# Pacing the indirect row scatters into rows0 and rows1 on the GpSimd queue

A Trainium2 kernel in raw Bass, reviewed for correctness before it was run.

## The reference

~~~python
import numpy as np
import jax
import jax.numpy as jnp
def _softmax(x, axis=-1):
    return jax.nn.softmax(x, axis=axis)
def _gelu(x):
    return jax.nn.gelu(x, approximate=True)
def _silu(x):
    return jax.nn.silu(x)
def _sigmoid(x):
    return jax.nn.sigmoid(x)
def _layernorm(x, axis=-1, eps=1e-05):
    m = jnp.mean(x, axis=axis, keepdims=True)
    v = jnp.var(x, axis=axis, keepdims=True)
    return (x - m) / jnp.sqrt(v + eps)
def _scatter_add(tgt, idx, src, axis=0):
    return tgt.at[idx].add(src)
def _segment_sum(src, seg, n):
    return jax.ops.segment_sum(src, seg, n)
kernel_name = 'mk_adaln_ffn_d2_seqx_r8_b8562f'
def setup_inputs(seed: int=0):
    np.random.seed(seed)
    _w = jnp.asarray
    def _rec_inputs():
        import jax
        import jax.numpy as jnp
        _rk = jax.random.key(seed)
        x = -7.109e-05 + 0.9999 * jax.random.normal(jax.random.fold_in(_rk, 1), (128, 32, 128), jnp.float32)
        _lenS = 32 - jax.random.randint(jax.random.fold_in(_rk, 7), (128,), 0, max(1, 32 // 4) + 1, jnp.int32)
        _lenS2 = 32 - jax.random.randint(jax.random.fold_in(_rk, 8), (128,), 0, max(1, 32 // 4) + 1, jnp.int32)
        itok_B_0_15 = jax.random.randint(jax.random.fold_in(_rk, 11), (128,), 0, 16, jnp.int32)
        itok_B_0_8 = jax.random.randint(jax.random.fold_in(_rk, 12), (128,), 0, 9, jnp.int32)
        return (x, itok_B_0_15, itok_B_0_8)
    x, itok_B_0_15, itok_B_0_8 = _rec_inputs()
    def _L0_cond_setup():
        import jax, jax.numpy as jnp
        import numpy as np
        B, N, C_IN, C_OUT, S = (64, 128, 128, 128, 16)
        key = jax.random.key(seed)
        kx, ks, kw, kb = jax.random.split(key, 4)
        scale = 1.0 / np.sqrt(C_IN)
        x = jax.random.normal(kx, (B, N, C_IN), dtype=jnp.float32)
        subjects = jax.random.randint(ks, (B,), 0, S, dtype=jnp.int64)
        weights = jax.random.normal(kw, (S, C_IN, C_OUT), dtype=jnp.float32) * scale
        b = jax.random.normal(kb, (S, C_OUT), dtype=jnp.float32) * scale
        return {'x': x, 'subjects': subjects, 'weights': weights, 'b': b}
    _L0_cond_all = _L0_cond_setup()
    _L0_cond_in = {k: v for k, v in _L0_cond_all.items() if k in ('weights', 'b')}
    del _L0_cond_all
    def _L0_ffn_setup():
        import jax, jax.numpy as jnp
        import numpy as np
        E = 16
        H = 128
        F = 256
        TOP_K = 1
        B, S = (2, 128)
        key = jax.random.key(seed)
        ks = jax.random.split(key, 7)
        s = 0.02
        return {'hidden_states': jax.random.normal(ks[0], (B, S, H), jnp.float32), 'w_router': jax.random.normal(ks[1], (E, H), jnp.float32) * s, 'gate_up_proj': jax.random.normal(ks[2], (E, H, 2 * F), jnp.float32) * s, 'down_proj': jax.random.normal(ks[3], (E, F, H), jnp.float32) * s, 'w_gate': jax.random.normal(ks[4], (F, H), jnp.float32) * s, 'w_up': jax.random.normal(ks[5], (F, H), jnp.float32) * s, 'w_down': jax.random.normal(ks[6], (H, F), jnp.float32) * s}
    _L0_ffn_all = _L0_ffn_setup()
    _L0_ffn_in = {k: v for k, v in _L0_ffn_all.items() if k in ('w_router', 'gate_up_proj', 'down_proj', 'w_gate', 'w_up', 'w_down')}
    del _L0_ffn_all
    def _L1_cond_setup():
        import jax, jax.numpy as jnp
        import numpy as np
        LN_EPS = 1e-05
        key = jax.random.key(seed)
        ks = jax.random.split(key, 8)
        B, S, H, A, L = (32, 256, 128, 32, 10)
        return {'hidden_states': jax.random.normal(ks[0], (B, S, H), dtype=jnp.float32), 'language_ids': jax.random.randint(ks[1], (B,), 0, L, dtype=jnp.int64), 'W1': jax.random.normal(ks[2], (L, H, A), dtype=jnp.float32) * (1.0 / np.sqrt(H)), 'b1': jnp.zeros((L, A), dtype=jnp.float32), 'W2': jax.random.normal(ks[3], (L, A, H), dtype=jnp.float32) * (1.0 / np.sqrt(A)), 'b2': jnp.zeros((L, H), dtype=jnp.float32), 'gamma': jnp.ones((L, H), dtype=jnp.float32), 'beta': jnp.zeros((L, H), dtype=jnp.float32)}
    _L1_cond_all = _L1_cond_setup()
    _L1_cond_in = {k: v for k, v in _L1_cond_all.items() if k in ('W1', 'b1', 'W2', 'b2', 'gamma', 'beta')}
    del _L1_cond_all
    def _L1_ffn_setup():
        import math
        import jax, jax.numpy as jnp
        import numpy as np
        H = 128
        F = 512
        E = 8
        TOP_K = 2
        CAP_FACTOR = 1.25
        MIN_CAP = 4
        SHARED_SCALE = 0.1
        def _top2_gating(logits, capacity):
            N, nE = logits.shape
            gates = jax.nn.softmax(logits, axis=-1)
            idx1 = jnp.argmax(gates, axis=-1)
            mask1 = jax.nn.one_hot(idx1, nE, dtype=gates.dtype)
            idx2 = jnp.argmax(gates * (1.0 - mask1), axis=-1)
            mask2 = jax.nn.one_hot(idx2, nE, dtype=gates.dtype)
            pos1 = jnp.cumsum(mask1, axis=0) - mask1
            mask1 = mask1 * (pos1 < capacity)
            pos2 = jnp.cumsum(mask2, axis=0) - mask2 + jnp.sum(mask1, axis=0, keepdims=True)
            mask2 = mask2 * (pos2 < capacity)
            g1 = jnp.sum(gates * mask1, axis=-1)
            g2 = jnp.sum(gates * mask2, axis=-1)
            denom = jnp.maximum(g1 + g2, jnp.finfo(gates.dtype).eps)
            g1, g2 = (g1 / denom, g2 / denom)
            loc1 = jnp.sum(pos1 * mask1, axis=-1).astype(jnp.int32)
            loc2 = jnp.sum(pos2 * mask2, axis=-1).astype(jnp.int32)
            oh1 = jax.nn.one_hot(loc1, capacity, dtype=gates.dtype)
            oh2 = jax.nn.one_hot(loc2, capacity, dtype=gates.dtype)
            combine = (g1[:, None] * mask1)[:, :, None] * oh1[:, None, :] + (g2[:, None] * mask2)[:, :, None] * oh2[:, None, :]
            dispatch = (combine > 0).astype(gates.dtype)
            return (combine, dispatch)
        key = jax.random.key(seed)
        ks = jax.random.split(key, 10)
        s_h = 1.0 / math.sqrt(H)
        s_f = 1.0 / math.sqrt(F)
        return {'hidden_states': jax.random.normal(ks[0], (2, 256, H), jnp.float32), 'router_w': jax.random.uniform(ks[1], (H, E), jnp.float32, -s_h, s_h), 'w1': jax.random.uniform(ks[2], (E, H, F), jnp.float32, -s_h, s_h), 'b1': jax.random.uniform(ks[3], (E, F), jnp.float32, -s_h, s_h), 'w2': jax.random.uniform(ks[4], (E, F, H), jnp.float32, -s_f, s_f), 'b2': jax.random.uniform(ks[5], (E, H), jnp.float32, -s_f, s_f), 'sw1': jax.random.uniform(ks[6], (H, F), jnp.float32, -s_h, s_h), 'sb1': jax.random.uniform(ks[7], (F,), jnp.float32, -s_h, s_h), 'sw2': jax.random.uniform(ks[8], (F, H), jnp.float32, -s_f, s_f), 'sb2': jax.random.uniform(ks[9], (H,), jnp.float32, -s_f, s_f)}
    _L1_ffn_all = _L1_ffn_setup()
    _L1_ffn_in = {k: v for k, v in _L1_ffn_all.items() if k in ('router_w', 'w1', 'b1', 'w2', 'b2', 'sw1', 'sb1', 'sw2', 'sb2')}
    del _L1_ffn_all
    return {'x': x, 'itok_B_0_15': itok_B_0_15, 'itok_B_0_8': itok_B_0_8, 'L0_cond_weights': _L0_cond_in['weights'], 'L0_cond_b': _L0_cond_in['b'], 'L0_ffn_w_router': _L0_ffn_in['w_router'], 'L0_ffn_gate_up_proj': _L0_ffn_in['gate_up_proj'], 'L0_ffn_down_proj': _L0_ffn_in['down_proj'], 'L0_ffn_w_gate': _L0_ffn_in['w_gate'], 'L0_ffn_w_up': _L0_ffn_in['w_up'], 'L0_ffn_w_down': _L0_ffn_in['w_down'], 'L1_cond_W1': _L1_cond_in['W1'], 'L1_cond_b1': _L1_cond_in['b1'], 'L1_cond_W2': _L1_cond_in['W2'], 'L1_cond_b2': _L1_cond_in['b2'], 'L1_cond_gamma': _L1_cond_in['gamma'], 'L1_cond_beta': _L1_cond_in['beta'], 'L1_ffn_router_w': _L1_ffn_in['router_w'], 'L1_ffn_w1': _L1_ffn_in['w1'], 'L1_ffn_b1': _L1_ffn_in['b1'], 'L1_ffn_w2': _L1_ffn_in['w2'], 'L1_ffn_b2': _L1_ffn_in['b2'], 'L1_ffn_sw1': _L1_ffn_in['sw1'], 'L1_ffn_sb1': _L1_ffn_in['sb1'], 'L1_ffn_sw2': _L1_ffn_in['sw2'], 'L1_ffn_sb2': _L1_ffn_in['sb2']}
def reference(x, itok_B_0_15, itok_B_0_8, L0_cond_weights, L0_cond_b, L0_ffn_w_router, L0_ffn_gate_up_proj, L0_ffn_down_proj, L0_ffn_w_gate, L0_ffn_w_up, L0_ffn_w_down, L1_cond_W1, L1_cond_b1, L1_cond_W2, L1_cond_b2, L1_cond_gamma, L1_cond_beta, L1_ffn_router_w, L1_ffn_w1, L1_ffn_b1, L1_ffn_w2, L1_ffn_b2, L1_ffn_sw1, L1_ffn_sb1, L1_ffn_sw2, L1_ffn_sb2):
    import jax
    import jax.numpy as jnp
    def _L0_cond_ref(x, subjects, weights, b):
        import jax, jax.numpy as jnp
        import numpy as np
        B, N, C_IN, C_OUT, S = (64, 128, 128, 128, 16)
        w = weights[subjects]
        out = jnp.einsum('bnc,bcd->bnd', x, w)
        out = out + b[subjects][:, None, :]
        return out
    def _L0_ffn_ref(hidden_states, w_router, gate_up_proj, down_proj, w_gate, w_up, w_down):
        import jax, jax.numpy as jnp
        import numpy as np
        E = 16
        H = 128
        F = 256
        TOP_K = 1
        B, S = (2, 128)
        b, s, h = hidden_states.shape
        x = hidden_states.reshape(-1, h)
        logits = x @ w_router.T
        _, top_idx = jax.lax.top_k(logits, TOP_K)
        mask = jax.nn.one_hot(top_idx, E, dtype=logits.dtype).sum(axis=1)
        scores = jax.nn.sigmoid(logits) * mask
        masked_inputs = scores.T[:, :, None] * x[None, :, :]
        gate_up = jnp.einsum('eth,ehf->etf', masked_inputs, gate_up_proj)
        gate, up = jnp.split(gate_up, 2, axis=-1)
        expert_out = jnp.einsum('etf,efh->eth', up * jax.nn.silu(gate), down_proj)
        shared = jax.nn.silu(x @ w_gate.T) * (x @ w_up.T) @ w_down.T
        out = shared + expert_out.sum(axis=0)
        return out.reshape(b, s, h)
    def _L1_cond_ref(hidden_states, language_ids, W1, b1, W2, b2, gamma, beta):
        import jax, jax.numpy as jnp
        import numpy as np
        LN_EPS = 1e-05
        w1 = W1[language_ids]
        w2 = W2[language_ids]
        h = jnp.einsum('bsh,bha->bsa', hidden_states, w1) + b1[language_ids][:, None, :]
        h = jax.nn.relu(h)
        adapted = jnp.einsum('bsa,bah->bsh', h, w2) + b2[language_ids][:, None, :]
        x = hidden_states + adapted
        mean = jnp.mean(x, axis=-1, keepdims=True)
        var = jnp.mean(jnp.square(x - mean), axis=-1, keepdims=True)
        normed = (x - mean) * jax.lax.rsqrt(var + LN_EPS)
        return normed * gamma[language_ids][:, None, :] + beta[language_ids][:, None, :]
    def _L1_ffn_ref(hidden_states, router_w, w1, b1, w2, b2, sw1, sb1, sw2, sb2):
        import math
        import jax, jax.numpy as jnp
        import numpy as np
        H = 128
        F = 512
        E = 8
        TOP_K = 2
        CAP_FACTOR = 1.25
        MIN_CAP = 4
        SHARED_SCALE = 0.1
        def _top2_gating(logits, capacity):
            N, nE = logits.shape
            gates = jax.nn.softmax(logits, axis=-1)
            idx1 = jnp.argmax(gates, axis=-1)
            mask1 = jax.nn.one_hot(idx1, nE, dtype=gates.dtype)
            idx2 = jnp.argmax(gates * (1.0 - mask1), axis=-1)
            mask2 = jax.nn.one_hot(idx2, nE, dtype=gates.dtype)
            pos1 = jnp.cumsum(mask1, axis=0) - mask1
            mask1 = mask1 * (pos1 < capacity)
            pos2 = jnp.cumsum(mask2, axis=0) - mask2 + jnp.sum(mask1, axis=0, keepdims=True)
            mask2 = mask2 * (pos2 < capacity)
            g1 = jnp.sum(gates * mask1, axis=-1)
            g2 = jnp.sum(gates * mask2, axis=-1)
            denom = jnp.maximum(g1 + g2, jnp.finfo(gates.dtype).eps)
            g1, g2 = (g1 / denom, g2 / denom)
            loc1 = jnp.sum(pos1 * mask1, axis=-1).astype(jnp.int32)
            loc2 = jnp.sum(pos2 * mask2, axis=-1).astype(jnp.int32)
            oh1 = jax.nn.one_hot(loc1, capacity, dtype=gates.dtype)
            oh2 = jax.nn.one_hot(loc2, capacity, dtype=gates.dtype)
            combine = (g1[:, None] * mask1)[:, :, None] * oh1[:, None, :] + (g2[:, None] * mask2)[:, :, None] * oh2[:, None, :]
            dispatch = (combine > 0).astype(gates.dtype)
            return (combine, dispatch)
        B, S, h = hidden_states.shape
        x = hidden_states.reshape(-1, h)
        N = x.shape[0]
        capacity = min(max(MIN_CAP, math.ceil(TOP_K * CAP_FACTOR * N / E)), N)
        logits = x @ router_w
        combine, dispatch = _top2_gating(logits, capacity)
        expert_in = jnp.einsum('nec,nh->ech', dispatch, x)
        hmid = jax.nn.silu(jnp.einsum('ech,ehf->ecf', expert_in, w1) + b1[:, None, :])
        expert_out = jnp.einsum('ecf,efh->ech', hmid, w2) + b2[:, None, :]
        y = jnp.einsum('nec,ech->nh', combine, expert_out)
        shared = jax.nn.silu(x @ sw1 + sb1) @ sw2 + sb2
        out = y + SHARED_SCALE * shared
        return out.reshape(B, S, h)
    x = x + _L0_ffn_ref(_L0_cond_ref(x, itok_B_0_15, L0_cond_weights, L0_cond_b), L0_ffn_w_router, L0_ffn_gate_up_proj, L0_ffn_down_proj, L0_ffn_w_gate, L0_ffn_w_up, L0_ffn_w_down)
    x = x + _L1_ffn_ref(_L1_cond_ref(x, itok_B_0_8, L1_cond_W1, L1_cond_b1, L1_cond_W2, L1_cond_b2, L1_cond_gamma, L1_cond_beta), L1_ffn_router_w, L1_ffn_w1, L1_ffn_b1, L1_ffn_w2, L1_ffn_b2, L1_ffn_sw1, L1_ffn_sb1, L1_ffn_sw2, L1_ffn_sb2)
    return x
_drawn_inputs = setup_inputs
def setup_inputs(seed=0):
    import zlib
    import numpy as np
    out = dict(_drawn_inputs(seed))
    spreads = {'L1_cond_b1': (0.0, 2.0),
     'L1_cond_b2': (0.0, 2.0),
     'L1_cond_gamma': (1.0, 0.6),
     'L1_cond_beta': (0.0, 0.8)}
    factors = {'L0_cond_weights': 4.116,
     'L0_cond_b': 8.0,
     'L0_ffn_w_router': 8.0,
     'L0_ffn_gate_up_proj': 8.0,
     'L0_ffn_down_proj': 8.0,
     'L0_ffn_w_gate': 4.247,
     'L0_ffn_w_up': 4.282,
     'L0_ffn_w_down': 4.589,
     'L1_ffn_b1': 36.024,
     'L1_ffn_b2': 195.52,
     'L1_ffn_sw1': 24.592,
     'L1_ffn_sb1': 64.0,
     'L1_ffn_sw2': 23.552,
     'L1_ffn_sb2': 200.0,
     'L1_cond_W1': 8.0,
     'L1_cond_W2': 8.0,
     'L1_ffn_router_w': 8.0,
     'L1_ffn_w1': 8.0,
     'L1_ffn_w2': 8.0}
    for name, (base, spread) in spreads.items():
        noise = np.random.default_rng([zlib.crc32(name.encode()), seed]).standard_normal(out[name].shape)
        drawn = base * np.exp(spread * noise) if base else spread * noise
        out[name] = jnp.asarray(drawn.astype(out[name].dtype))
    for name, factor in factors.items():
        out[name] = (out[name] * factor).astype(out[name].dtype)
    return out
~~~

## The kernel before

This version passed the check below.

Parts that the change does not touch are left out, as marked.

~~~python
import concourse.bass as bass
from concourse import mybir
from contextlib import ExitStack
def adaln_moe_two_layers(
    nc: bass.Bass,
    x: bass.AP,
    subj: bass.AP,
    lang: bass.AP,
    c0_w: bass.AP,
    c0_b: bass.AP,
    f0_router: bass.AP,
    f0_gate_up: bass.AP,
    f0_down: bass.AP,
    f0_sh_gate: bass.AP,
    f0_sh_up: bass.AP,
    f0_sh_down: bass.AP,
    c1_w1: bass.AP,
    c1_b1: bass.AP,
    c1_w2: bass.AP,
    c1_b2: bass.AP,
    c1_gamma: bass.AP,
    c1_beta: bass.AP,
# ... lines 23 to 32 left out
):
# ... lines 34 to 37 left out
    ALU = mybir.AluOpType
    ACT = mybir.ActivationFunctionType
    AX = mybir.AxisListType
    ds = bass.ds
    P = 128
    T, H = x.shape
    B = subj.shape[1]
    S = T // B
    NSUB = c0_w.shape[0]
# ... lines 47 to 49 left out
    NLANG = c1_b2.shape[0]
    A = c1_w1.shape[1] // NLANG
    E1, _, F1 = f1_w1.shape
    C1 = F1 // P
    TOP_K = 2
    CAP = min(max(4, -(-TOP_K * 5 * T // (4 * E1))), T)
    SHARED_SCALE = 0.1
    LN_EPS = 1e-5
    BIG = 2.0 ** 120
    TINY = 1.1920929e-07
    FLOOR = -87.0
    NT = T // P
    G = 4
    NG = NT // G
    GB = G * P // S
    GP = G * P
    QB = P // S
    NLATE = 2
    NBLK = NT + E0 - 1
    NBLKP = -(-NBLK // 4) * 4
    U = 2
    UP = U * P
    GPE = CAP // UP
    NQ = E1 * GPE
    ROW = H + 2
    FAR = 65536
    DROP = 16384
    HID = NLANG * A
    NCH = -(-HID // P)
    TAIL = HID - (NCH - 1) * P
    LASTK = TAIL + NLANG
    KROWS = [P] * (NCH - 1) + [LASTK]
    assert CAP % UP == 0 and TAIL % 32 == 0 and NG % 2 == 0 and E1 % 2 == 0 and GPE % 2 == 1
    rows0 = nc.dram_tensor("rows0", (NBLKP * P, ROW), fp32).ap()
    back0 = nc.dram_tensor("back0", (T, H), fp32).ap()
    rows1 = nc.dram_tensor("rows1", (E1 * CAP, ROW), fp32).ap()
    back1 = nc.dram_tensor("back1", (TOP_K * T, H), fp32).ap()
    back1b = nc.dram_tensor("back1b", (T, H), fp32).ap()
# ... lines 88 to 95 left out
    with ctx:
        def sb(name, shape, dt=fp32):
            return ctx.enter_context(nc.sbuf_tensor(name, shape, dt))
        def sem(name):
            return ctx.enter_context(nc.semaphore(name))
# ... lines 101 to 103 left out
        with ExitStack() as layer0:
            def sb0(name, shape, dt=fp32):
                return layer0.enter_context(nc.sbuf_tensor(name, shape, dt))
# ... lines 107 to 109 left out
            with nc.sbuf_tensor("w_raw", [P, E0 * F0x2], fp32) as w_raw:
# ... lines 111 to 126 left out
        NX = GPE
# ... lines 128 to 182 left out
        RT = NT // 4
        assert RT % G == 0
        W = NT * E0
# ... lines 186 to 195 left out
        NR = NT // RT
        KQ = E0 * RT
# ... lines 198 to 228 left out
        PS = [ctx.enter_context(nc.psum_tensor(f"PS{i}", [P, 512], fp32)) for i in range(8)]
# ... lines 230 to 263 left out
        scored = sem("scored")
        sc0 = [sem(f"sc0_{k}") for k in range(2)]
        rk0 = sem("rk0")
        bx_rows = sem("bx_rows")
# ... lines 268 to 311 left out
        codes1 = sem("codes1")
        sc1 = [[sem(f"sc1_{k}{h}") for h in range(2)] for k in range(2)]
        s_sp = sem("s_sp")
        s_gu = sem("s_gu")
        s_sl = sem("s_sl")
        s_dn = sem("s_dn")
        s_ac = sem("s_ac")
        gx_ld = [sem(f"gx_ld{k}") for k in range(NX)]
        gy_st = [sem(f"gy_st{k}") for k in range(2)]
        w_ld = [sem(f"w_ld{k}") for k in range(2)]
        wb_ld = [sem(f"wb_ld{k}") for k in range(2)]
        q_xt = sem("q_xt")
        q_xc = sem("q_xc")
        q_xl = sem("q_xl")
        w_sp = sem("w_sp")
        q_gu = sem("q_gu")
        q_sl = sem("q_sl")
        q_dn = sem("q_dn")
        q_oc = sem("q_oc")
        q_ix = sem("q_ix")
        fy_ld = [sem(f"fy_ld{g}") for g in range(NG)]
        zeroB = sem("zeroB")
        f_sc = sem("f_sc")
        f_sb = sem("f_sb")
        f_k0 = sem("f_k0")
        f_ac = sem("f_ac")
        o_st = sem("o_st")
        pool_turn = sem("pool_turn")
        block = ctx.enter_context(nc.Block())
        mm = nc.tensor.matmul
        def at(ap, i):
            return ap[i] if isinstance(i, int) else ap[ds(i, 1)].squeeze(0)
        def residual(ops, eng, n):
            eng.wait_ge(y0_ld[n % 4], 16 * (n // 4 + 1))
            a = acc[:, n * G:(n + 1) * G, :]
            ops.tensor_tensor(a, a, y0g[n % 4][:, :, :], ALU.add).then_inc(x1_done, 1)
        round_tiles = [RT] * (NT // RT - 2) + [G] * (2 * RT // G)
        first_tiles = [sum(round_tiles[:r]) for r in range(len(round_tiles))]
        NR1 = len(round_tiles)
        last_groups = [(i0 + n) // G - 1 for i0, n in zip(first_tiles, round_tiles)]
        assert RT == 2 * G and NG == 8
        def round_of(a, r):
            i0 = first_tiles[r]
            quarter = a[:, i0 // RT * RT * E1:(i0 // RT + 1) * RT * E1].rearrange("p (e i) -> p e i", i=RT)
            return quarter[:, :, i0 % RT:i0 % RT + round_tiles[r]]
        def split_rounds(n):
            return range(max(n - 3, 0) * (E0 // 2) // (NG - 2), max(n - 2, 0) * (E0 // 2) // (NG - 2))
        def tile(buf, i):
            return buf[:, i * P:(i + 1) * P]
        @block.sync
        def _(sp):
            sp.dma_start(acc[:, 0:G, :], x_g[0]).then_inc(x_ld[0], 16)
            sp.dma_start(w0off[:, :], subj).then_inc(ld_small, 16)
            sp.dma_start(acc[:, G:2 * G, :], x_g[1]).then_inc(x_ld[1], 16)
            sp.dma_start(subjI[:, :], subj.partition_broadcast(NSUB)).then_inc(ld_tab, 16)
            sp.dma_start(langI[:, :], lang.partition_broadcast(NLANG)).then_inc(ld_tab, 16)
            for dst, src in ((c0bs[:, :], c0_b), (gam[:, :], c1_gamma), (bet[:, :], c1_beta),
                             (rt0[:, :], f0_router), (rt1[:, :], f1_router)):
                sp.dma_start(dst, src).then_inc(ld_tab, 16)
            for g in range(2, NG):
                sp.dma_start(acc[:, g * G:(g + 1) * G, :], x_g[g]).then_inc(x_ld[g], 16)
            sp.wait_ge(poolk, 3)
            zw = ROW * 4
            for r in range(0, NBLKP * P, P * 4):
                sp.dma_start(rows0[r:r + P * 4, :].rearrange("(p a) r -> p (a r)", p=P),
                             zrow[:, 0:zw]).then_inc(zero0, 16)
            sp.dma_start(shg[:, :], f0_sh_gate).then_inc(ld_sh0, 16)
            sp.dma_start(shu[:, :], f0_sh_up).then_inc(ld_sh0, 16)
            sp.dma_start(shd[:, :, :], f0_sh_down.rearrange("(c p) h -> p c h", p=P)).then_inc(ld_sh0, 16)
            for r in range(E0 // 2):
                sp.dma_start(w_raw[:, r * 2 * F0x2:(r + 1) * 2 * F0x2].rearrange("p (e f) -> p e f", e=2),
                             f0_gate_up[2 * r:2 * r + 2].rearrange("e p f -> p e f")).then_inc(g_ld[r], 16)
            sp.dma_start(w_dn[:, :].rearrange("p (e c h) -> p e c h", e=E0, c=C0),
                         f0_down.rearrange("e (c p) h -> p e c h", p=P)).then_inc(ld_dn, 16)
            for r in range(0, E1 * CAP, P * 4):
                sp.dma_start(rows1[r:r + P * 4, :].rearrange("(p a) r -> p (a r)", p=P),
                             zrow[:, 0:zw]).then_inc(zero1, 16)
            for r in range(0, TOP_K * T, P * 8):
                sp.dma_start(back1[r:r + P * 8, :].rearrange("(p a) h -> p (a h)", p=P),
                             zrow[:, 0:8 * H]).then_inc(zero1, 16)
            sp.wait_ge(dve_ready, 1)
            sp.dma_start(a_w1[:, 0:HID], c1_w1).then_inc(ld_l1, 16)
            for c in range(NCH - 1):
                sp.dma_start(a_w2[:, c, :], c1_w2[c * P:(c + 1) * P, :]).then_inc(ld_l1, 16)
                sp.dma_start(a_b1[:, c:c + 1], c1_b1[c * P:(c + 1) * P, :]).then_inc(ld_l1, 16)
            c = NCH - 1
            sp.dma_start(a_w2[0:TAIL, c, :], c1_w2[c * P:HID, :]).then_inc(ld_l1, 16)
            sp.dma_start(a_w2[TAIL:LASTK, c, :], c1_b2).then_inc(ld_l1, 16)
            sp.dma_start(a_b1[0:TAIL, c:c + 1], c1_b1[c * P:HID, :]).then_inc(ld_l1, 16)
            sp.dma_start(sw1[:, :], f1_sh_w1).then_inc(ld_l1, 16)
            sp.dma_start(sw2[:, :, :], f1_sh_w2.rearrange("(c p) h -> p c h", p=P)).then_inc(ld_l1, 16)
            sp.dma_start(sb1[:, :], f1_sh_b1).then_inc(ld_l1, 16)
            sp.dma_start(sb2[:, :], f1_sh_b2.partition_broadcast(P)).then_inc(ld_l1, 16)
            def load_block(j, s, first=False):
                if not first:
                    sp.wait_ge(e_ac, j - 3)
                sp.dma_start(blk_x[s][:, :], at(rows0_b, j)).then_inc(bx_ld[s], 16)
            for k in range(2):
                sp.wait_ge(sc0[k], 16 * (NT // 2))
            for j in range(4):
                load_block(j, j, first=True)
            with sp.Fori(0, NBLKP // 4 - 1) as it:
                for s in range(4):
                    load_block(it * 4 + (4 + s), s)
            for s in range(4):
                sp.wait_ge(by_st[s], 16 * (NBLKP // 4))
            for g in range(NG):
                if g >= 4:
                    sp.wait_ge(x1_done, g - 3)
                sp.dma_start(y0g[g % 4][:, :, :], back0_g[g]).then_inc(y0_ld[g % 4], 16)
            for r in range(0, T, P * 8):
                sp.dma_start(back1b[r:r + P * 8, :].rearrange("(p a) h -> p (a h)", p=P),
                             zrow[:, 0:8 * H]).then_inc(zeroB, 16)
            def load_weights(e, k, split=None):
                if split is not None:
                    sp.wait_ge(w_sp, split)
                sp.dma_start(w1r[k][:, :], at(f1_w1, e)).then_inc(w_ld[k], 16)
            def load_rest(e, k, free_at=None):
                if free_at is not None:
                    sp.wait_ge(q_oc, free_at)
                sp.dma_start(w2r[k][:, :, :], at(f1_w2, e).rearrange("(c p) h -> p c h", p=P)).then_inc(wb_ld[k], 16)
                sp.dma_start(b1r[k][:, :], at(f1_b1, e)).then_inc(wb_ld[k], 16)
                sp.dma_start(b2r[k][:, :], f1_b2[ds(e, 1), :].partition_broadcast(P)).then_inc(wb_ld[k], 16)
            def load_group(m, k, first=False):
                if not first:
                    sp.wait_ge(q_xt, m - (NX - 1))
                    sp.wait_ge(q_ix, m - (NX - 1))
                sp.dma_start(grp_x[k][:, :, :], at(rows1_q, m)).then_inc(gx_ld[k], 16)
            for e in range(2):
                load_weights(e, e)
                load_rest(e, e)
            for k in range(TOP_K):
                for h in range(2):
                    sp.wait_ge(sc1[k][h], 16 * (NT // 2))
            for m in range(NX):
                load_group(m, m, first=True)
            with sp.Fori(0, E1 // 2 - 1) as it:
                for u in range(2 * GPE):
                    load_group(it * (2 * GPE) + (NX + u), u % NX)
                    if u == 0:
                        load_weights(it * 2 + 2, 0, it * 4 + 2)
                    if u == GPE:
                        load_rest(it * 2 + 2, 0, it * (2 * GPE) + GPE)
                        load_weights(it * 2 + 3, 1, it * 4 + 4)
                    if u == 2 * GPE - 1:
                        load_rest(it * 2 + 3, 1, it * (2 * GPE) + 2 * GPE)
            for m in range(NX + (E1 // 2 - 1) * 2 * GPE, NQ):
                load_group(m, m % NX)
            for k in range(2):
                sp.wait_ge(gy_st[k], 16 * U * ((NQ - GPE + 1 - k) // 2))
            for g in range(NG):
                for k in range(TOP_K):
                    sp.dma_start(back[k][g][:, :, :], back1_g[k, g]).then_inc(fy_ld[g], 16)
            for k in range(2):
                sp.wait_ge(gy_st[k], 16 * U * (NQ // 2))
            sp.wait_ge(w_sp, 2 * E1)
            sp.wait_ge(b_nt, NG)
            for g in range(NG):
                sp.wait_ge(fy_ld[g], 16 * TOP_K)
                sp.dma_start(lastY[g], back1b_g[g]).then_inc(fy_ld[g], 16)
            for g in range(NG):
                sp.wait_ge(f_ac, g + 1)
                sp.dma_start(out_g[g], acc[:, g * G:(g + 1) * G, :]).then_inc(o_st, 16)
            sp.wait_ge(o_st, 16 * NG)
        @block.gpsimd
        def _(pool):
            gp = nc.gpsimd
            gp.memset(ident[:, :], 0.0).then_inc(poolk, 1)
            pool.wait_ge(poolk, 1)
            gp.affine_select(out=ident[:, :], in_=ident[:, :], compare_op=ALU.not_equal, fill=1.0,
                             base=0, pattern=[[-1, P]], channel_multiplier=1).then_inc(poolk, 1)
            gp.memset(zrow[:, :], 0.0).then_inc(poolk, 1)
            gp.memset(tri[:, :], -1.0).then_inc(poolk, 1)
            gp.memset(ones_b[:, :], 1.0).then_inc(poolk, 1)
            gp.memset(rst1[:, :], 1.0).then_inc(poolk, 1)
            gp.memset(rstL[:, :], 1.0).then_inc(poolk, 1)
            pool.wait_ge(poolk, 7)
            gp.affine_select(out=tri[:, :], in_=tri[:, :], compare_op=ALU.is_ge, fill=0.0,
                             base=0, pattern=[[-1, P]], channel_multiplier=1).then_inc(poolk, 1)
            gp.memset(rst1[:, :].rearrange("p (e i) -> p e i", i=RT)[:, :, 0:1], 0.0).then_inc(poolk, 1)
            gp.memset(rstL[:, :].rearrange("p (e i) -> p e i", i=NT)[:, :, 0:1], 0.0).then_inc(poolk, 1)
            gp.iota(rowI[:, :], pattern=[[1, 1]], base=0, channel_multiplier=1).then_inc(poolk, 1)
            gp.iota(codes[:, :], pattern=[[-P, NT]], base=FAR, channel_multiplier=-1,
                    allow_small_or_imprecise_dtypes=True).then_inc(poolk, 1)
            gp.iota(revE[:, :], pattern=[[-1, E0]], base=E0, channel_multiplier=0,
                    allow_small_or_imprecise_dtypes=True).then_inc(poolk, 1)
            gp.iota(baseE[:, :], pattern=[[CAP, E1]], base=-DROP, channel_multiplier=0,
                    allow_small_or_imprecise_dtypes=True).then_inc(poolk, 1)
            gp.iota(colL[:, 0:HID], pattern=[[1, NLANG], [0, A]], base=0, channel_multiplier=0,
                    allow_small_or_imprecise_dtypes=True).then_inc(poolk, 1)
            gp.iota(colL[:, HID:NCH * P], pattern=[[1, NCH * P - HID]], base=0, channel_multiplier=0,
                    allow_small_or_imprecise_dtypes=True).then_inc(poolk, 1)
            gp.memset(ones_f[:, :], 1.0).then_inc(poolk, 1)
            gp.memset(epsc[:, :], LN_EPS).then_inc(poolk, 1)
            pool.wait_ge(poolk, 18)
            gp.tensor_copy(disp[:, :, H:H + 1], codes[:, :].unsqueeze(2)).then_inc(codes0, 1)
            pool.wait_ge(zero0, 16 * (NBLKP // 4))
            pool.wait_ge(codes0, 1)
            for t in range(NT):
                if t % RT == 0:
                    pool.wait_ge(slots0, t // RT + 1)
                    pool.wait_ge(scored, t // RT + 1)
                    pool.wait_ge(tok_done, (t + RT) // G)
                gp.indirect_dma_start(rows0, bass.IndirectOffsetOnAxis(ap=slot[:, 0, t:t + 1], axis=0),
                                      disp[:, t, :], None, bounds_check=NBLKP * P - 1,
                                      oob_is_err=False).then_inc(sc0[t // G % 2], 16)
            last_token = pool.to_reg(T - 1)
            with pool.Fori(0, NBLKP // 8) as it:
                for c in range(8):
                    s = c % 4
                    pool.wait_ge(e_oc, it * 8 + (c + 1))
                    pool.sem_inc(pool_turn)
                    gp.indirect_dma_start(back0, bass.IndirectOffsetOnAxis(ap=blk_i[c][:, 0:1], axis=0),
                                          blk_y[s][:, :], None, bounds_check=last_token,
                                          oob_is_err=False).then_inc(by_st[s], 16)
            pool.wait_ge(acc0, NG - NLATE)
            pool.wait_ge(x1_done, 2)
            for n in range(2, NG):
                pool.wait_ge(acc0, n + 1)
                residual(gp, pool, n)
            pool.wait_ge(zero1, 16 * (E1 * CAP // (4 * P) + TOP_K * T // (8 * P)))
            HT = NT // 2
            for k in range(TOP_K):
                for t in range(NT):
                    if k == 0 and t in first_tiles:
                        r = first_tiles.index(t)
                        pool.wait_ge(slots1, r + 1)
                        pool.wait_ge(b_tk, (t + round_tiles[r]) // G)
                    if k == 1 and t == 0:
                        pool.wait_ge(slots1, NR1 + 1)
                    gp.indirect_dma_start(rows1, bass.IndirectOffsetOnAxis(ap=slot[:, k, t:t + 1], axis=0),
                                          disp[:, t, :], None, bounds_check=E1 * CAP - 1,
                                          oob_is_err=False).then_inc(sc1[k][t // HT], 16)
                    if (k, t) in ((0, NT - 8), (1, HT - 8)):
                        h = k
                        pool.wait_ge(sc1[0][h], 16 * HT)
                        half = slice(h * HT, (h + 1) * HT)
                        gp.tensor_scalar(disp[:, half, H:H + 1], codes[:, half].unsqueeze(2), float(-T), None,
                                         ALU.add).then_inc(codes1, 1)
                        pool.wait_ge(codes1, h + 1)
            last_row = pool.to_reg(TOP_K * T - 1)
            def scatter(q, v, back, last):
                k = v % 2
                pool.wait_ge(q_oc, q + 1)
                pool.sem_inc(pool_turn)
                for u in range(U):
                    gp.indirect_dma_start(back, bass.IndirectOffsetOnAxis(ap=grp_i[v % NX][:, u:u + 1], axis=0),
                                          grp_y[k][:, u, :], None, bounds_check=last,
                                          oob_is_err=False).then_inc(gy_st[k], 16)
            with pool.Fori(0, E1 // 2 - 1) as it:
                for v in range(2 * GPE):
                    scatter(it * (2 * GPE) + v, v, back1, last_row)
            pool.wait_ge(zeroB, 16 * (T // (8 * P)))
            for q in range(NQ - 2 * GPE, NQ):
                if q < NQ - GPE:
                    scatter(q, q, back1, last_row)
                else:
                    scatter(q, q, back1b, last_token)
        @block.scalar
        def _(eng):
            sc = nc.scalar
            def cp(dst, src):
                return sc.activation(dst, src, ACT.Copy)
            eng.dma_start(c0w[:, :].rearrange("p (s h) -> p s h", s=NSUB),
                          c0_w.rearrange("s p h -> p s h")).then_inc(ld_c0w, 16)
            eng.preload_act_table(ACT.Sigmoid)
            def copy_x(n):
                eng.wait_ge(pe_xt, n + 1)
                cp(xT[n % 2][:, :], PS[0][:, :]).then_inc(xT_done, 1)
            def sigmoid(r):
                eng.wait_ge(mx0, r + 1)
                sc.activation(disp[:, r * RT:(r + 1) * RT, H + 1], m1[:, r * RT:(r + 1) * RT],
                              ACT.Sigmoid).then_inc(scored, 1)
            copy_x(0)
            for n in range(NG + 1):
                if n < NG:
                    if n + 1 < NG:
                        copy_x(n + 1)
                    if n >= 3 and n % 2 == 1:
                        sigmoid((n - 3) // 2)
                    for b in range(QB):
                        eng.wait_ge(pe_c, QB * n + b + 1)
                        cp(condS[b * S:(b + 1) * S, :, :],
                           PS[1 + b][0:S, :].rearrange("p (i h) -> p i h", h=H)).then_inc(condA, 1)
                if n >= 1:
                    eng.wait_ge(pe_tok, n)
                    cp(disp[:, (n - 1) * G:n * G, 0:H],
                       PS[7][:, :].rearrange("p (i h) -> p i h", h=H)).then_inc(tok_done, 1)
                    for r in split_rounds(n):
                        eng.wait_ge(g_ld[r], 16)
                        for e in (2 * r, 2 * r + 1):
                            cp(w_guh[:, e * F0x2:(e + 1) * F0x2],
                               w_raw[:, e * F0x2:(e + 1) * F0x2]).then_inc(g_hi, 1)
            sigmoid(NR - 1)
            eng.preload_act_table(ACT.Silu)
            def shared0_silu(n):
                for c in range(C0):
                    eng.wait_ge(pe_gu, 2 * C0 * n + 2 * c + 1)
                    if n >= 1:
                        eng.wait_ge(act_done, C0 * (n - 1) + c + 1)
                    sc.activation(sil[:, c, :], PS[2 * c][:, :], ACT.Silu).then_inc(sil_done, 1)
            for n in range(NG - NLATE):
                shared0_silu(n)
            def copy_xT(j, k):
                eng.wait_ge(e_xt, j + 1)
                cp(blk_xh[k][:, :], PS[5 + k][:, 0:P]).then_inc(e_xc, 1)
            def silu(j, k, s):
                eng.wait_ge(e_gu, j + 1)
                sc.activation(blk_s[k][:, :], PS[k][:, 0:F0], ACT.Silu,
                              scale=blk_x[s][:, H + 1:H + 2]).then_inc(e_sl, 1)
            def copy_aT(j, k):
                eng.wait_ge(e_ta, j + 1)
                cp(blk_aT[k][:, :], PS[2 + k][:, 0:F0]).then_inc(e_at, 1)
            def act_stage(j, k, s, first=False, last=False):
                if not last:
                    copy_xT(j + 1, 1 - k)
                silu(j, k, s)
                if not first:
                    copy_aT(j - 1, 1 - k)
            copy_xT(0, 0)
            for j in range(4):
                act_stage(j, j % 2, j % 4, first=j == 0)
            with eng.Fori(0, NBLKP // 4 - 2) as it:
                for s in range(4):
                    act_stage(it * 4 + (4 + s), s % 2, s)
            for j in range(NBLKP - 4, NBLKP):
                act_stage(j, j % 2, j % 4, last=j == NBLKP - 1)
            copy_aT(NBLKP - 1, (NBLKP - 1) % 2)
            for n in range(NG - NLATE, NG):
                shared0_silu(n)
            eng.wait_ge(ld_l1, 16 * (2 * (NCH - 1) + 8))
            def copy_x1(n):
                eng.wait_ge(b_xt, n + 1)
                cp(xh[n % 2][:, :], PS[0][:, :]).then_inc(b_xc, 1)
            def copy_rows(m):
                eng.wait_ge(b_bt, m + 1)
                cp(disp[:, m * G:(m + 1) * G, 0:H],
                   PS[6][:, :].rearrange("p (i h) -> p i h", h=H)).then_inc(b_tk, 1)
            def shared1_silu(n):
                for c in range(C1):
                    eng.wait_ge(s_gu, C1 * n + c + 1)
                    eng.wait_ge(b_w2, NG)
                    if n >= 2:
                        eng.wait_ge(s_dn, n - 1)
                    sc.activation(act[n % 2][:, c, :], PS[c][:, :], ACT.Silu,
                                  bias=sb1[:, c:c + 1]).then_inc(s_sl, 1)
            copy_x1(0)
            for n in range(NG + 2):
                if n + 1 < NG:
                    copy_x1(n + 1)
                if n < NG:
                    for c in range(NCH):
                        eng.wait_ge(b_w1, NCH * n + c + 1)
                        if n >= 2:
                            eng.wait_ge(b_w2, n - 1)
                        sc.activation(act[n % 2][0:KROWS[c], c, :], PS[1 + c][0:KROWS[c], :], ACT.Relu,
                                      bias=a_b1[0:KROWS[c], c:c + 1]).then_inc(b_rl, 1)
                if 1 <= n < NG + 1:
                    k = (n - 1) % 2
                    eng.wait_ge(b_var, n)
                    sc.activation(rstd[k][:, :], mv[:, :, 1], ACT.Sqrt, bias=epsc[:, :]).then_inc(b_std, 1)
                if n == NG + 1:
                    shared1_silu(0)
                if 3 <= n:
                    copy_rows(n - 3)
                if 1 <= n < NG + 1:
                    eng.wait_ge(b_nb, n)
                    for i in range(G):
                        ins = sc.activation(nrm[k][:, i, :], nrm[k][:, i, :], ACT.Identity,
                                            scale=rstd[k][:, i:i + 1], bias=nmr[k][:, i:i + 1])
                    ins.then_inc(b_nm, 1)
                if n == NG:
                    eng.preload_act_table(ACT.Silu)
            copy_rows(NG - 1)
            for n in range(1, NG):
                shared1_silu(n)
                if n == 2:
                    eng.wait_ge(ex_in, 1)
                    sc.activation(t1[:, 0:NT * E1], t1[:, 0:NT * E1], ACT.Exp).then_inc(ex_out, 1)
                    eng.preload_act_table(ACT.Silu)
            def q_copy(q, k):
                eng.wait_ge(q_xt, q + 1)
                cp(xh[k][:, 0:UP], PS[0][:, 0:UP]).then_inc(q_xc, 1)
            def q_silu(q, k, e, biases=None):
                if biases is not None:
                    eng.wait_ge(wb_ld[e], biases)
                for c in range(C1):
                    if c % 2 == 0:
                        eng.wait_ge(q_gu, q * (C1 // 2) + (c // 2 + 1))
                    sc.activation(act[k][:, c, 0:UP], PS[1 + k * (C1 // 2) + c // 2][:, (c % 2) * UP:(c % 2 + 1) * UP],
                                  ACT.Silu, bias=b1r[e][:, c:c + 1]).then_inc(q_sl, 1)
            def q_stage(q, b, it48=0, last=False):
                if not last:
                    q_copy(q + 1, (b + 1) % 2)
                q_silu(q, b % 2, b // GPE % 2,
                       it48 + (b // (2 * GPE) + 1) * 48 if b % GPE == 0 else None)
            q_copy(0, 0)
            q_stage(0, 0)
            with eng.Fori(0, E1 // 2 - 1) as it:
                for u in range(2 * GPE):
                    q_stage(it * (2 * GPE) + (1 + u), 1 + u, it * 48)
            def scale_second(g):
                eng.wait_ge(fy_ld[g], 16 * TOP_K)
                for i in range(G):
                    ins = sc.activation(back[1][g][:, i, :], back[1][g][:, i, :], ACT.Copy,
                                        scale=wk[:, 1, g * G + i:g * G + i + 1])
                ins.then_inc(f_sc, 1)
            for q in range(1 + (E1 // 2 - 1) * 2 * GPE, NQ):
                q_stage(q, q, last=q == NQ - 1)
                if q == NQ - 2:
                    scale_second(0)
            for g in range(1, NG):
                scale_second(g)
            for g in range(1, NG, 2):
                eng.wait_ge(fy_ld[g], 16 * (TOP_K + 1))
                for i in range(G):
                    ins = sc.activation(lastY[g][:, i, :], lastY[g][:, i, :], ACT.Copy,
                                        scale=wkB[:, g * G + i:g * G + i + 1])
                ins.then_inc(f_sb, 1)
        @block.vector
        def _(dve):
            v = nc.vector
            chain = [0]
            def link(ins):
                chain[0] += 1
                ins.then_inc(dch, 1)
                dve.wait_ge(dch, chain[0])
            def bc(ap, shape):
                return ap.to_broadcast(shape)
            v.memset(a_w1[:, HID:NCH * P], 0.0)
            link(v.memset(w_at[:, :, :], 0))
# ... lines 743 to 918 left out
            WE = NT * E1
# ... lines 920 to 1149 left out
        def _(pe):
# ... lines 1151 to 1318 left out
            WE = NT * E1
# ... lines 1320 to 1487 left out
def kernel(**inputs):
# ... lines 1489 to 1528 left out
    args = [nc.dram_tensor(f"in_{k}", a.shape, mybir.dt.from_np(a.dtype), kind="ExternalInput").ap()
            for k, a in arrays.items()]
    res = nc.dram_tensor("out_x", (nb * ns, h), mybir.dt.float32, kind="ExternalOutput").ap()
# ... lines 1532 to 1535 left out
~~~

## The change

The change limits how many indirect scatters the GpSimd queue holds at once while it writes token rows into `rows0` (layer 0) and `rows1` (layer 1). Before issuing scatter number t, the queue waits until scatter t-2 has been counted on its completion semaphore, so at most two are outstanding. It reuses the existing `sc0` and `sc1` semaphores and derives each threshold from the position of scatter t-2 within its semaphore. Data, indices and the consumers' waits stay as they were.

~~~diff
--- before.py
+++ after.py
@@ -511,8 +511,10 @@
                 if t % RT == 0:
                     pool.wait_ge(slots0, t // RT + 1)
                     pool.wait_ge(scored, t // RT + 1)
                     pool.wait_ge(tok_done, (t + RT) // G)
+                if t >= 2:
+                    pool.wait_ge(sc0[(t - 2) // G % 2], 16 * ((t - 2) // (2 * G) * G + (t - 2) % G + 1))
                 gp.indirect_dma_start(rows0, bass.IndirectOffsetOnAxis(ap=slot[:, 0, t:t + 1], axis=0),
                                       disp[:, t, :], None, bounds_check=NBLKP * P - 1,
                                       oob_is_err=False).then_inc(sc0[t // G % 2], 16)
             last_token = pool.to_reg(T - 1)
@@ -538,8 +540,11 @@
                         pool.wait_ge(slots1, r + 1)
                         pool.wait_ge(b_tk, (t + round_tiles[r]) // G)
                     if k == 1 and t == 0:
                         pool.wait_ge(slots1, NR1 + 1)
+                    if k * NT + t >= 2:
+                        kl, tl = divmod(k * NT + t - 2, NT)
+                        pool.wait_ge(sc1[kl][tl // HT], 16 * (tl % HT + 1))
                     gp.indirect_dma_start(rows1, bass.IndirectOffsetOnAxis(ap=slot[:, k, t:t + 1], axis=0),
                                           disp[:, t, :], None, bounds_check=E1 * CAP - 1,
                                           oob_is_err=False).then_inc(sc1[k][t // HT], 16)
                     if (k, t) in ((0, NT - 8), (1, HT - 8)):
~~~

## The check

The check is the build for the chip, then a run in the instruction-level simulator with its race detector on. The run must end, and the outputs must be finite and agree with the reference within bounds. The ways it can end:

A. it passes
B. a data race: two accesses to the same memory (SBUF, PSUM or DRAM) that nothing orders, a PSUM bank conflict among them
C. a semaphore race: a wait that different increments can meet, or an increment or clear that is not ordered with a wait and can change what the wait sees
D. deadlock or hang: instructions wait on each other for ever, whether the build finds the cycle, the simulator stops, or the run times out
E. NaN or inf turns up in an output or on the way
F. wrong values: finite, but they differ from the reference by more than the check allows
G. a read of memory that was never written or still holds another tile's data, or an access out of bounds
H. the build refuses the kernel: no space, an operand or instruction that the hardware rules do not allow, or a check of the builder such as low-precision accumulation
I. the chip stops the program with an error

## The review, before the run

Sizes: T = 4096, NT = 32, G = 4, HT = 16, CAP = 1280. Each scatter adds 16 to its semaphore.

**Threshold arithmetic.** Layer 0 puts scatter t on `sc0[t // G % 2]`.
- Scatters 0–3 and 8–11 go to `sc0[0]`; 4–7 and 12–15 go to `sc0[1]`.
- The formula gives 16 for t-2 = 0, 64 for 3, 16 for 4 (on `sc0[1]`) and 80 for 8. Each is the cumulative count through scatter t-2.
- Layer 1 uses `16 * (tl % HT + 1)` on `sc1[kl][tl // HT]`. At k = 1, t = 0 it gives kl = 0, tl = 30 and threshold 240. The counts are right.

**Deadlock.** Every threshold is covered by scatters already issued on the same queue, and they need nothing from GpSimd afterwards. No cycle appears. The final waits, `16 * (NT // 2)` on sync and `16 * HT` before the `codes1` rewrite, still match the totals.

**What a threshold proves (least trusted place).** At t = 2, scatters 0 and 1 have both been issued, both with `.then_inc(sc0[t // G % 2], 16)` on `sc0[0]`. The new wait is `sc0[0] >= 16`.
- Nothing orders completion of scatter 0 against scatter 1. No wait stands between their issues, because the throttle begins at t = 2.
- Scatter 1 alone can bring the count to 16, and so can a mixture of both scatters' sixteen engine increments. The wait does not identify scatter 0.
- The Trainium skill, "DMA: Bandwidth & Descriptors", states that two in-flight DMAs sharing a semaphore can satisfy a wait meant for the first, and that sharing a queue does not order completions.

The pattern repeats. At t = 3 the wait is for 32 with scatters 1 and 2 possibly outstanding. At t = 4 it is for 48 with 2 and 3 outstanding. Only t = 5 is clean within the first group: `sc0[0] >= 64` needs all four, and scatter 4 counts on `sc0[1]`.

Layer 1 is worse, since sixteen consecutive scatters share each `sc1[k][h]`. A depth of two needs adjacent scatters on different semaphores. Parity by t would do; parity by groups of four does not.

The old code avoids this shape wherever it is visible:
- `x_ld[g]`, `g_ld[r]`, `bx_ld[s]` and `fy_ld[g]` give each load in flight its own semaphore.
- The old waits on `sc0` and `sc1` ask for the whole issued total.
- `fy_ld[g]` receives its third load only after a wait for the first two.

The numerical result does not depend on the new waits, so wrong values are unlikely. A detector that checks whether a wait has a unique set of contributing increments should still object. A pass would require it to treat DMAs from one queue as completing in order.

**Data hazards.** The `disp[:, half, H:H + 1]` rewrite still follows the full `sc1[0][h]` wait. Sources of k = 0 rows remain protected as before. Readers of `rows0` and `rows1` still wait for every scatter. Zeroing is still ordered by `zero0` and `zero1`. No new memory race is found.

**Bounds, layout, dtypes.** The DMA operands, `bounds_check` and offsets are unchanged. For t < 2 the guard prevents a negative index. `HT` is defined before its use, and `kl` and `tl` are Python integers.

**PSUM and numerics.** No compute instruction or bank use is touched. Later scatters may stall GpSimd longer, but its consumers already wait on semaphores.

**Build.** The additions are static waits on existing semaphores, so no new allocation or operand form appears.

Chances: A 19%, B 3%, C 73%, D 2%, E 0.5%, F 1%, G 0.5%, H 0.5%, I 0.5%.

Forecast: C.

## The result

The version failed with a semaphore race.

~~~text
SemaphoreRace: Pool (I-488) waits for semaphore $149 sc0_0 >= 16, which can be met by Pool (I-482) (incremented it to 16) and also by Pool (I-485) (incremented it to 32): on hardware the wait may pass after either.
~~~

## The repair

A later version passed the same check. Against the failing version:

~~~diff
--- before.py
+++ after.py
@@ -507,22 +507,22 @@
             gp.tensor_copy(disp[:, :, H:H + 1], codes[:, :].unsqueeze(2)).then_inc(codes0, 1)
             pool.wait_ge(zero0, 16 * (NBLKP // 4))
             pool.wait_ge(codes0, 1)
             for t in range(NT):
                 if t % RT == 0:
                     pool.wait_ge(slots0, t // RT + 1)
                     pool.wait_ge(scored, t // RT + 1)
                     pool.wait_ge(tok_done, (t + RT) // G)
                 if t >= 2:
-                    pool.wait_ge(sc0[(t - 2) // G % 2], 16 * ((t - 2) // (2 * G) * G + (t - 2) % G + 1))
+                    pool.wait_ge(sc0[t % 2], 16 * (t // 2))
                 gp.indirect_dma_start(rows0, bass.IndirectOffsetOnAxis(ap=slot[:, 0, t:t + 1], axis=0),
                                       disp[:, t, :], None, bounds_check=NBLKP * P - 1,
-                                      oob_is_err=False).then_inc(sc0[t // G % 2], 16)
+                                      oob_is_err=False).then_inc(sc0[t % 2], 16)
             last_token = pool.to_reg(T - 1)
             with pool.Fori(0, NBLKP // 8) as it:
                 for c in range(8):
                     s = c % 4
                     pool.wait_ge(e_oc, it * 8 + (c + 1))
                     pool.sem_inc(pool_turn)
                     gp.indirect_dma_start(back0, bass.IndirectOffsetOnAxis(ap=blk_i[c][:, 0:1], axis=0),
                                           blk_y[s][:, :], None, bounds_check=last_token,
                                           oob_is_err=False).then_inc(by_st[s], 16)
@@ -535,27 +535,26 @@
             HT = NT // 2
             for k in range(TOP_K):
                 for t in range(NT):
                     if k == 0 and t in first_tiles:
                         r = first_tiles.index(t)
                         pool.wait_ge(slots1, r + 1)
                         pool.wait_ge(b_tk, (t + round_tiles[r]) // G)
                     if k == 1 and t == 0:
                         pool.wait_ge(slots1, NR1 + 1)
-                    if k * NT + t >= 2:
-                        kl, tl = divmod(k * NT + t - 2, NT)
-                        pool.wait_ge(sc1[kl][tl // HT], 16 * (tl % HT + 1))
+                    n = k * NT + t
+                    if n >= 2:
+                        pool.wait_ge(sc1[(n - 2) // NT][t % 2], 16 * ((n - 2) % NT // 2 + 1))
                     gp.indirect_dma_start(rows1, bass.IndirectOffsetOnAxis(ap=slot[:, k, t:t + 1], axis=0),
                                           disp[:, t, :], None, bounds_check=E1 * CAP - 1,
-                                          oob_is_err=False).then_inc(sc1[k][t // HT], 16)
+                                          oob_is_err=False).then_inc(sc1[k][t % 2], 16)
                     if (k, t) in ((0, NT - 8), (1, HT - 8)):
                         h = k
-                        pool.wait_ge(sc1[0][h], 16 * HT)
                         half = slice(h * HT, (h + 1) * HT)
                         gp.tensor_scalar(disp[:, half, H:H + 1], codes[:, half].unsqueeze(2), float(-T), None,
                                          ALU.add).then_inc(codes1, 1)
                         pool.wait_ge(codes1, h + 1)
             last_row = pool.to_reg(TOP_K * T - 1)
             def scatter(q, v, back, last):
                 k = v % 2
                 pool.wait_ge(q_oc, q + 1)
                 pool.sem_inc(pool_turn)
~~~

## Which parts matter

Each of these was run through the same check:

- only the part of the repair at lines 516 to 519 (from `pool.wait_ge(sc0[(t - 2) // G % 2], 16 * ((t - 2) // (2 * G) * G + (t `) of the failing version: failed with a semaphore race, as before
- only the part of the repair at lines 544 to 552 (from `if k * NT + t >= 2:`) of the failing version: failed with a semaphore race, as before

## Why

**The fault.** Most of the paced waits count on a semaphore that a younger scatter, already issued, also increments. In layer 0 the wait is `pool.wait_ge(sc0[(t - 2) // G % 2], 16 * ((t - 2) // (2 * G) * G + (t - 2) % G + 1))`. The scatter ends in `.then_inc(sc0[t // G % 2], 16)`. With G = 4, scatters 0 to 3 all count on `sc0[0]`.

**The message.** The threshold of 16 on `sc0[0]` arises only at t = 2, so that trip holds the reported wait.
- Scatters 0 and 1 have been issued before it, with no wait on either between them, because the pacing starts at t = 2.
- The tool's Pool I-482 (to 16) and I-485 (to 32) are therefore scatters 0 and 1.
- The wait needs 16 and the semaphore can collect 32. Either scatter can supply the 16, so passing does not prove that scatter 0 has finished.

**How far it reaches.** The threshold is always the cumulative count through scatter t-2, while scatters up to t-1 have been issued. The wait is exact only if scatter t-1 counts on a different semaphore.
- In layer 0 that holds only where t-1 is a multiple of 4: t = 5, 9, 13, 17, 21, 25 and 29. The other 23 of the 30 waits are ambiguous.
- In layer 1, `sc1[k][t // HT]` keeps 16 consecutive scatters together. With n = k * NT + t, only n = 17, 33 and 49 are exact, and 59 of 62 waits are ambiguous.

**What cures it.** The repair moves the increments to `sc0[t % 2]` and `sc1[k][t % 2]`, so neighbouring scatters never share a semaphore.
- Layer 0 then waits for `16 * (t // 2)` on `sc0[t % 2]`. At t = 4 this is 32, from scatters 0 and 2, and nothing else has been issued there.
- Layer 1 waits for `16 * ((n - 2) % NT // 2 + 1)`. At n = 32 it asks 256 of `sc1[0][0]`, which is all sixteen even scatters. At n = 34 it asks 16 of `sc1[1][0]`, where only one scatter has been issued.
- Every threshold equals the whole total issued on its semaphore, so no subset can meet it. This is a cure and does not merely silence the check. The depth of two now holds.
- Each semaphore still ends at 16 * (NT // 2), so the sync engine's final waits need no change.

**The removed wait.** `pool.wait_ge(sc1[0][h], 16 * HT)` goes because its meaning changed. After the scatter of k = 0, t = 24, only 13 even scatters have been issued, which is 208. Waiting there for 256 would block the queue that must issue the rest (not run).
- The new paced waits replace its protection. By k = 0, t = 24 they have covered scatters 0 to 22, and the rewrite touches `disp` tiles 0 to 15.
- By k = 1, t = 8 the waits at n = 32 and n = 33 have covered all of k = 0.

Computing `n` once is only a rewriting.

**Part runs.** The layer 0 part alone and the layer 1 part alone each failed with a semaphore race. Both layers carried the fault, and both parts are needed.

**Not settled.** The messages of the part runs are not printed. By the arithmetic, the first of them leaves ambiguous paced waits on `sc1` alone. Nothing shows which other waits the checker would have listed.

## On a chip

The wait could pass early on a chip: the Trainium skill, "DMA: Bandwidth & Descriptors", says that increments of two DMAs in flight on one semaphore can together meet a wait meant for the first. In the printed code the harm would be a looser limit on outstanding scatters, not wrong rows, because the `disp` rewrite and the sync loads still wait for full totals. No run on a chip is shown.

## The review in hindsight

The review was right, and the deciding step was "At t = 2, scatters 0 and 1 have both been issued, both with `.then_inc(sc0[t // G % 2], 16)` on `sc0[0]`." It asked what the count proves after finding the count itself correct, and it named the wait that the tool reported. Its remark "Parity by t would do; parity by groups of four does not" matches the repair.

Three flaws are real.
- It lists `fy_ld[g]` among semaphores with one load each in flight. The k loop puts two loads on it. `sp.wait_ge(fy_ld[g], 16 * TOP_K)` asks for both before the third is issued, as the review's own later line notes.
- At t = 3 it names only scatters 1 and 2 as possibly outstanding. The ambiguous wait at t = 2 leaves scatter 0 open too.
- Its parity suggestion does not mention that `pool.wait_ge(sc1[0][h], 16 * HT)` would then, at h = 0, ask for scatters not yet issued.

## What to carry to other kernels

When a wait is added to limit how many DMAs are outstanding, list everything that any engine may have issued on that semaphore before the wait passes. A threshold below that whole total does not say which DMA has finished, unless something else orders them. A rolling depth of two, where one DMA is waited for while the next is still in flight, needs those neighbours on different semaphores, and a correct cumulative count does not replace that. After remapping increments, recheck every other wait on the same semaphores, because an old threshold may then depend on work behind it in the queue.
